# A change to a kernel

A Trainium2 kernel in Tile. Each change is traced through the code before it is run; then its result is given, and at the end why.

## The inputs

From the reference program:

~~~python
kernel_name = 'mk_gnn_resnorm_d1_gnn_r8_42d599'
_drawn_inputs = setup_inputs
def setup_inputs(seed: int=0):
    np.random.seed(seed)
    _w = jnp.asarray
    def _rec_inputs():
        import jax
        import jax.numpy as jnp
        _gk = jax.random.key(seed)
        x = -0.000202 + 1 * jax.random.normal(jax.random.fold_in(_gk, 1), (6250, 128), jnp.float32)
        src = jax.random.randint(jax.random.fold_in(_gk, 2), (100000,), 0, 6250, jnp.int32)
        dst = jnp.minimum((6250 * jax.random.uniform(jax.random.fold_in(_gk, 3), (100000,)) ** 2.0).astype(jnp.int32), 49999)
        _o = jnp.argsort(dst, stable=True)
        src = src[_o]
        dst = dst[_o]
        return (x, src, dst)
    x, src, dst = _rec_inputs()
    def _L0_gnn_setup():
        import jax, jax.numpy as jnp
        import numpy as np
        N_NODES = 6250
        N_EDGES = 100000
        NODE_DIM = 128
        HIDDEN = 256
        def _glorot(key, shape):
            fan_in, fan_out = (shape[0], shape[1])
            lim = np.sqrt(6.0 / (fan_in + fan_out)).astype(np.float32)
            return jax.random.uniform(key, shape, jnp.float32, -lim, lim)
        key = jax.random.key(seed)
        ks = jax.random.split(key, 12)
        node_features = jax.random.normal(ks[0], (N_NODES, NODE_DIM), jnp.float32)
        edge_index = jax.random.randint(ks[1], (2, N_EDGES), 0, N_NODES, jnp.int64)
        return {'node_features': node_features, 'edge_index': edge_index, 'Wm1': _glorot(ks[2], (2 * NODE_DIM, HIDDEN)), 'bm1': jnp.zeros((HIDDEN,), jnp.float32), 'Wm2': _glorot(ks[3], (HIDDEN, HIDDEN)), 'bm2': jnp.zeros((HIDDEN,), jnp.float32), 'Wm3': _glorot(ks[4], (HIDDEN, NODE_DIM)), 'bm3': jnp.zeros((NODE_DIM,), jnp.float32), 'Wn1': _glorot(ks[5], (2 * NODE_DIM, HIDDEN)), 'bn1': jnp.zeros((HIDDEN,), jnp.float32), 'Wn2': _glorot(ks[6], (HIDDEN, NODE_DIM)), 'bn2': jnp.zeros((NODE_DIM,), jnp.float32)}
    _L0_gnn_all = _L0_gnn_setup()
    _L0_gnn_in = {k: v for k, v in _L0_gnn_all.items() if k in ('Wm1', 'bm1', 'Wm2', 'bm2', 'Wm3', 'bm3', 'Wn1', 'bn1', 'Wn2', 'bn2')}
    del _L0_gnn_all
    return {'x': x, 'src': src, 'dst': dst, 'L0_gnn_Wm1': _L0_gnn_in['Wm1'], 'L0_gnn_bm1': _L0_gnn_in['bm1'], 'L0_gnn_Wm2': _L0_gnn_in['Wm2'], 'L0_gnn_bm2': _L0_gnn_in['bm2'], 'L0_gnn_Wm3': _L0_gnn_in['Wm3'], 'L0_gnn_bm3': _L0_gnn_in['bm3'], 'L0_gnn_Wn1': _L0_gnn_in['Wn1'], 'L0_gnn_bn1': _L0_gnn_in['bn1'], 'L0_gnn_Wn2': _L0_gnn_in['Wn2'], 'L0_gnn_bn2': _L0_gnn_in['bn2']}
def setup_inputs(seed=0):
    import zlib
    import numpy as np
    out = dict(_drawn_inputs(seed))
    spreads = {'L0_gnn_bm1': (0.0, 0.79),
     'L0_gnn_bm2': (0.0, 0.382),
     'L0_gnn_bm3': (0.0, 0.382),
     'L0_gnn_bn1': (0.0, 0.1),
     'L0_gnn_bn2': (0.0, 0.1)}
    factors = {}
    for name, (base, spread) in spreads.items():
        noise = np.random.default_rng([zlib.crc32(name.encode()), seed]).standard_normal(out[name].shape)
        drawn = base * np.exp(spread * noise) if base else spread * noise
        out[name] = jnp.asarray(drawn.astype(out[name].dtype))
    for name, factor in factors.items():
        out[name] = (out[name] * factor).astype(out[name].dtype)
    return out
~~~

## The kernel

This version passes the check below.

~~~python
from contextlib import ExitStack
import concourse.bass as bass
import concourse.tile as tile
from concourse import mybir
from concourse.bass import ds
from concourse.masks import make_identity
from concourse._compat import with_exitstack
F32 = mybir.dt.float32
F32R = mybir.dt.float32r
I32 = mybir.dt.int32
AF = mybir.ActivationFunctionType
ALU = mybir.AluOpType
AX = mybir.AxisListType
ENG = mybir.EngineType
PSUM = bass.MemoryType.PSUM
DRAM = bass.MemoryType.DRAM
P = 128
EPS = 1e-5
NONE = 16384
WN = 32
WB = 64
@with_exitstack
def kernel_body(
    ctx: ExitStack,
    tc: tile.TileContext,
    x: bass.AP,
    src: bass.AP,
    dst: bass.AP,
    wm1: bass.AP,
    bm1: bass.AP,
    wm2: bass.AP,
    bm2: bass.AP,
    wm3: bass.AP,
    bm3: bass.AP,
    wn1: bass.AP,
    bn1: bass.AP,
    wn2: bass.AP,
    bn2: bass.AP,
    out: bass.AP,
):
    nc = tc.nc
    N, D = x.shape
    E = src.shape[0]
    H = wm1.shape[1]
    HC = H // P
    GT = 4
    NW = 2
    WE = 2 * P
    GE = GT * P
    NG = -(-E // GE)
    NGF = E // GE
    LAST = E - NGF * GE
    LT = -(-LAST // P)
    NT = -(-N // P)
    NTF = N // P
    NPAD = -(-(N - 1 + WB) // 16) * 16
    R = NG // 2
    assert D == P and HC == 2 and NG == NGF + 1 and NG == 2 * R and R <= P
    assert LT == 2 and N < NONE and NT * P < NPAD and WB == 2 * WN
    const = ctx.enter_context(tc.tile_pool(name="const", bufs=1))
    dram = ctx.enter_context(tc.tile_pool(name="dram", bufs=1, space=DRAM))
    srcT = const.tile([P, NG, GT], I32, name="srcT")
    dloc = const.tile([P, NG, GT], F32, name="dloc")
    pbase = const.tile([P, NG, NW], F32, name="pbase")
    tilei = const.tile([1, NG * GT], I32, name="tilei")
    basei = const.tile([1, NG * NW], I32, name="basei")
    morei = const.tile([1, NG], I32, name="morei")
    groups_i = const.tile([1, 1], I32, name="groups_i")
    x_sb = const.tile([P, NT, D], F32, name="x_sb")
    xT = const.tile([P, NT * P], F32, name="xT")
    acc = const.tile([P, HC + 1, NPAD], F32, name="acc")
    atab = dram.tile([NT * P, H], F32, name="atab")
    btab = dram.tile([NPAD, H], F32, name="btab")
    rtab = dram.tile([NT * P], F32, name="rtab")
    ident = const.tile([P, P], F32, name="ident")
    make_identity(nc, ident)
    ones = const.tile([P, P], F32, name="ones")
    nc.vector.memset(ones, 1.0)
    iota_n = const.tile([P, 1, WN], F32, name="iota_n")
    nc.gpsimd.iota(iota_n, pattern=[[0, 1], [1, WN]], base=0, channel_multiplier=0,
                   allow_small_or_imprecise_dtypes=True)
    iota_p = const.tile([P, 1], F32, name="iota_p")
    for k in range(2):
        nc.gpsimd.iota(iota_p[k * WB:(k + 1) * WB, :], pattern=[[0, 1]], base=0,
                       channel_multiplier=1, allow_small_or_imprecise_dtypes=True)
    eps = const.tile([P, 1], F32, name="eps")
    nc.vector.memset(eps, EPS)
    def load_rows(eng, t, edges):
        row = 2 * GE
        full = E // row // 16 * 16
        eng.dma_start(t[:full, :], edges[: full * row].rearrange("(r e) -> r e", e=row))
        for r in range(full, R):
            n = min(row, E - r * row)
            eng.dma_start(t[r:r + 1, :n], edges[r * row:r * row + n].rearrange("(r e) -> r e", r=1))
    w1 = const.tile([P, 2, H], F32, name="w1")
    w2 = const.tile([P, HC, H], F32, name="w2")
    w3 = const.tile([P, HC, D], F32, name="w3")
    b1 = const.tile([P, HC], F32, name="b1")
    b2 = const.tile([P, HC], F32, name="b2")
    nb2 = const.tile([P, 1, H], F32, name="nb2")
    b3 = const.tile([P, 1], F32, name="b3")
    b23 = const.tile([P, 1], F32, name="b23")
    bu1 = const.tile([P, HC], F32, name="bu1")
    bu2 = const.tile([P, 1, D], F32, name="bu2")
    edge = ExitStack()
    ld = edge.enter_context(tc.tile_pool(name="ld", bufs=4, side="right"))
    with tc.tile_pool(name="prep", bufs=1) as prep, tc.tile_pool(
        name="brow", bufs=4
    ) as brow, tc.tile_pool(name="pp", bufs=4, space=PSUM) as pp, tc.tile_pool(
        name="pb", bufs=3, space=PSUM
    ) as pb:
        src_i = prep.tile([R, 2 * GE], I32, name="src_i")
        dst_i = prep.tile([R, 2 * GE], I32, name="dst_i", tag="dst_i")
        tail = E // (2 * GE) // 16 * 16
        nc.vector.memset(src_i[tail:, :], 0)
        nc.vector.memset(dst_i[tail:, :], NONE)
        with tc.high_priority():
            nc.scalar.dma_start(w1, wm1.rearrange("(k p) h -> p k h", p=P))
            load_rows(nc.scalar, dst_i, dst)
            load_rows(nc.gpsimd, src_i, src)
            with nc.allow_non_contiguous_dma(reason="a bias, one value a partition"):
                nc.gpsimd.dma_start(b1, bm1.rearrange("(c p) -> p c", p=P))
                nc.gpsimd.dma_start(b2, bm2.rearrange("(c p) -> p c", p=P))
                nc.gpsimd.dma_start(b3, bm3.rearrange("(c p) -> p c", p=P))
                nc.gpsimd.dma_start(bu1, bn1.rearrange("(c p) -> p c", p=P))
            nc.gpsimd.dma_start(nb2[:, 0, :], bm2.rearrange("(o h) -> o h", o=1).to_broadcast([P, H]))
            nc.gpsimd.dma_start(bu2[:, 0, :], bn2.rearrange("(o h) -> o h", o=1).to_broadcast([P, D]))
            t = 0
            for n in (2, 2, 4, 8, 8, 8, 8, 8):
                n = min(n, NTF - t)
                nc.sync.dma_start(
                    x_sb[:, t:t + n, :],
                    x[t * P:(t + n) * P, :].rearrange("(t p) d -> p t d", p=P),
                )
                t += n
            assert t == NTF
            nc.sync.dma_start(x_sb[:N - NTF * P, NTF, :], x[NTF * P:, :])
        nc.sync.dma_start(w2, wm2.rearrange("(k p) h -> p k h", p=P))
        nc.sync.dma_start(w3, wm3.rearrange("(k p) h -> p k h", p=P))
        nc.vector.memset(xT[:, N:], 0.0)
        PIECE = NPAD // 8
        for c in range(HC + 1):
            for k in range(8):
                nc.gpsimd.memset(acc[:, c, k * PIECE:(k + 1) * PIECE], 0.0)
        nc.sync.dma_start(btab[NT * P:, :], acc[:NPAD - NT * P, 0, :H])
        src_f = src_i.bitcast(F32).rearrange("r (s e) -> r s e", s=2)
        dst_f = prep.tile([R, 2, GE], F32, name="dst_f")
        nc.vector.tensor_copy(dst_f.rearrange("r s e -> r (s e)"), dst_i)
        nc.vector.tensor_copy(src_f.rearrange("r s e -> r (s e)"), src_i)
        RT, RP = 2 * GT, 2 * NW
        RW = RT + RP + 2
        lm = prep.tile([R, RW, 1], F32, name="lm")
        least = lm[:, :RT, 0]
        pairs = lm[:, RT:RT + RP, 0]
        most = prep.tile([R, RT], F32, name="most")
        real = prep.tile([R, 2, GE], F32, name="real", tag="dst_i")
        nc.vector.tensor_reduce(least, dst_f.rearrange("r s (j e) -> r (s j) e", j=GT), AX.X, ALU.min)
        nc.vector.tensor_scalar_min(least, least, float(N - 1))
        halves = [lm[:, k:RT:2, 0] for k in range(2)]
        nc.vector.tensor_tensor(pairs, halves[0], halves[1], op=ALU.min)
        for half in halves:
            nc.vector.scalar_tensor_tensor(half, pairs, float(WB - WN), half, op0=ALU.add, op1=ALU.min)
        nc.vector.scalar_tensor_tensor(real, dst_f, float(N), dst_f, op0=ALU.is_lt, op1=ALU.mult)
        nc.vector.tensor_reduce(most, real.rearrange("r s (j e) -> r (s j) e", j=GT), AX.X, ALU.max)
        span_i = prep.tile([R, RT], I32, name="span_i")
        nc.vector.tensor_tensor(most, most, least, op=ALU.max)
        nc.vector.tensor_sub(span_i, most, least)
        nc.vector.tensor_scalar(span_i, span_i, 5, None, op0=ALU.logical_shift_right)
        more = prep.tile([R, RT], F32, name="more")
        nc.vector.tensor_copy(more, span_i)
        nc.vector.tensor_reduce(lm[:, RT + RP:, 0], more.rearrange("r (s j) -> r s j", s=2), AX.X, ALU.max)
        order = ExitStack()
        order.enter_context(tc.manual_schedule(engines={ENG.PE}))
        FIRST = 12
        def table(t0, m, k, tab, eng):
            bt = brow.tile([P, 4, H], F32, name="bt")
            for i in range(0, m, 2):
                n = min(2, m - i)
                pbt = pb.tile([P, 2, H], F32, name="pbt")
                for a in range(n):
                    nc.tensor.matmul(pbt[:, a, :], xT[:, (t0 + i + a) * P:(t0 + i + a + 1) * P], w1[:, k, :],
                                     start=True, stop=True)
                if (t0 >= FIRST or k == 1) and (t0 + i) // 2 % 3:
                    nc.vector.tensor_copy(bt[:, i:i + n], pbt[:, :n])
                else:
                    nc.scalar.copy(bt[:, i:i + n], pbt[:, :n])
            eng.dma_start(tab[t0 * P:(t0 + m) * P, :].rearrange("(t p) h -> p t h", p=P), bt[:, :m, :])
        def turn(t0):
            m = min(4, NT - t0)
            pt = pp.tile([P, 4, P], F32, name="pt", tag="pp")
            for i in range(m):
                n = min(P, N - (t0 + i) * P)
                nc.tensor.transpose(pt[:, i, :n], x_sb[:n, t0 + i, :], ident[:n, :n])
            w = min(m * P, N - t0 * P)
            nc.scalar.copy(xT[:, t0 * P:t0 * P + w], pt.rearrange("p i n -> p (i n)")[:, :w])
        def a_rows(t0):
            if t0 + 4 < NT:
                turn(t0 + 4)
            table(t0, min(4, NT - t0), 0, atab, nc.sync)
        turn(0)
        for t0 in range(0, FIRST, 4):
            a_rows(t0)
        def spread_out(k, n):
            diag = prep.tile([R, GT, R], F32, name="diag", bufs=2)
            nc.vector.tensor_tensor(diag[:, :n], ident[:R, :R].rearrange("p (o r) -> p o r", o=1).to_broadcast([R, n, R]),
                                    lm[:, k:k + n].to_broadcast([R, n, R]), op=ALU.mult)
            spread = pp.tile([P, GT, R], F32, name="spread", tag="pp")
            nc.tensor.matmul(spread[:, :n], ones[:R, :], diag[:, :n], start=True, stop=True)
            return spread[:, :n]
        base = prep.tile([P, R, RT], F32, name="base")
        for k in range(2):
            spread = spread_out(k * GT, GT)
            nc.vector.tensor_copy(base[:, :, k * GT:(k + 1) * GT], spread.rearrange("p w r -> p r w"))
        nc.vector.tensor_copy(tilei, base[0:1].rearrange("p r w -> p (r w)"))
        spread = spread_out(RT, RP)
        nc.vector.tensor_copy(basei.rearrange("p (r w) -> p r w", w=RP), spread[0:1].rearrange("p w r -> p r w"))
        nc.vector.tensor_scalar(pbase.rearrange("p (r s) w -> p r (s w)", s=2), spread.rearrange("p w r -> p r w"),
                                iota_p, None, op0=ALU.add)
        spread = spread_out(RT + RP, 2)
        more_w = prep.tile([1, NG], F32, name="more_w")
        nc.vector.tensor_copy(more_w.rearrange("p (r w) -> p r w", w=2), spread[0:1].rearrange("p w r -> p r w"))
        nc.vector.tensor_copy(morei, more_w)
        most_more = prep.tile([1, 1], F32, name="most_more")
        nc.vector.tensor_reduce(most_more, more_w[:, :NGF], AX.X, ALU.max)
        nc.vector.tensor_scalar(groups_i, most_more, 1.0, float(NGF), op0=ALU.min, op1=ALU.mult)
        for s in range(2):
            ps = pp.tile([P, GT, R], F32, name="ps", tag="pp")
            pd = pp.tile([P, GT, R], F32, name="pd", tag="pp")
            for j in range(GT):
                nc.tensor.transpose(pd[:, j, :], dst_f[:, s, j * P:(j + 1) * P], ident[:R, :R])
                nc.tensor.transpose(ps[:, j, :], src_f[:, s, j * P:(j + 1) * P], ident[:R, :R])
            nc.vector.tensor_copy(
                srcT.rearrange("p (r s) j -> p s j r", s=2)[:, s], ps)
            nc.vector.tensor_sub(
                dloc.rearrange("p (r s) j -> p s j r", s=2)[:, s], pd,
                base[:, :, s * GT:(s + 1) * GT].rearrange("p r j -> p j r"))
        for t0 in range(FIRST, NT, 4):
            a_rows(t0)
        pb3 = pp.tile([P, 1], F32, name="pb3", tag="pp")
        for c in range(HC):
            nc.tensor.matmul(pb3, w3[:, c, :], b2[:, c:c + 1], start=(c == 0), stop=(c == HC - 1))
        nc.vector.tensor_add(b23, b3, pb3)
        nc.vector.tensor_scalar(nb2, nb2, -1.0, None, op0=ALU.mult)
        for t0 in range(0, NT, 4):
            table(t0, min(4, NT - t0), 1, btab, nc.scalar)
    dst_row = dst.rearrange("(o e) -> o e", o=1)
    late = ctx.enter_context(tc.tile_pool(name="late", bufs=1))
    wu1 = late.tile([P, 2, H], F32, name="wu1")
    wu2 = late.tile([P, HC, D], F32, name="wu2")
    nc.sync.dma_start(wu1, wn1.rearrange("(k p) h -> p k h", p=P))
    nc.sync.dma_start(wu2, wn2.rearrange("(k p) h -> p k h", p=P))
    with edge, tc.tile_pool(name="wk", bufs=2) as wk, tc.tile_pool(
        name="p1", bufs=4, space=PSUM
    ) as p1, tc.tile_pool(name="p2", bufs=2, space=PSUM) as p2, tc.tile_pool(
        name="pa", bufs=1, space=PSUM
    ) as pa, tc.tile_pool(name="pt", bufs=1, space=PSUM) as ptp:
        NH2 = 3
        h2s = [wk.tile([P, GT, H + 1], F32, name=f"h2_{i}", bufs=1) for i in range(NH2)]
        for t in h2s:
            nc.vector.memset(t[:, :, H:], 1.0)
        def fetch(g, idx, nt, firsts):
            ag = ld.tile([P, GT, H], F32, name="ag")
            for j in range(nt):
                nc.gpsimd.indirect_dma_start(
                    out=ag[:, j, :], out_offset=None, in_=atab[:, :],
                    in_offset=bass.IndirectOffsetOnAxis(ap=idx[:, j:j + 1], axis=0))
            db = ld.tile([P, GE], I32, name="db", bufs=3)
            if nt < GT:
                nc.vector.memset(db, NONE)
                nc.sync.dma_start(db[:, :LAST], dst_row[:, ds(g * GE, LAST)].to_broadcast([P, LAST]))
            else:
                nc.sync.dma_start(db, dst_row[:, ds(g * GE, GE)].to_broadcast([P, GE]))
            bw = ld.tile([P, NW, H], F32, name="bw", bufs=3)
            for w, first in enumerate(firsts):
                for k in range(2):
                    nc.sync.dma_start(bw[k * WB:(k + 1) * WB, w, :], btab[ds(first, WB), :])
            return ag, db, bw
        def hot(got, pb_cols, dl, nt):
            ag, db, bw = got
            nw = nt // 2
            bs = wk.tile([P, NW, H], F32R, name="bs")
            nc.scalar.copy(bs[:, :nw], bw[:, :nw])
            nc.vector.tensor_sub(bs[WB:, :nw], bw[WB:, :nw], bs[WB:, :nw].bitcast(F32))
            oht = wk.tile([P, GE], F32R, name="oht")
            for w in range(nw):
                edges = slice(w * WE, (w + 1) * WE)
                nc.vector.tensor_scalar(oht[:, edges], db[:, edges], pb_cols[:, w:w + 1], None, op0=ALU.is_equal)
            oh = wk.tile([P, GT, WN], F32, name="oh", bufs=3)
            nc.vector.tensor_tensor(oh[:, :nt, :], iota_n.to_broadcast([P, nt, WN]),
                                    dl.rearrange("p (j o) -> p j o", o=1).to_broadcast([P, nt, WN]),
                                    op=ALU.is_equal)
            return bs, oht, oh
        def first_layer(ag, bs, oht, nt):
            ne = nt * P
            phs = [p1.tile([P, GE], F32, name="ph") for _ in range(HC)]
            for c in range(HC):
                for j in range(nt):
                    nc.tensor.matmul(phs[c][:, j * P:(j + 1) * P], ag[:, j, c * P:(c + 1) * P], ident,
                                     is_transpose=True, start=(j == 0), stop=False,
                                     skip_group_check=True)
            for w in range(nt // 2):
                edges = slice(w * WE, (w + 1) * WE)
                for c in range(HC):
                    nc.tensor.matmul(phs[c][:, edges], bs[:, w, c * P:(c + 1) * P], oht[:, edges],
                                     start=False, stop=True, skip_group_check=True)
            h1 = wk.tile([P, HC, GE], F32, name="h1")
            for c in range(HC):
                nc.scalar.activation(h1[:, c, :ne], phs[c][:, :ne], AF.Relu, bias=b1[:, c:c + 1])
            return h1
        def second_layer(h1, h2, nt):
            for j0 in range(0, nt, 2):
                ph2 = p2.tile([P, 2, H], F32, name="ph2")
                for a in range(2):
                    for c in range(HC):
                        nc.tensor.matmul(ph2[:, a, :], h1[:, c, (j0 + a) * P:(j0 + a + 1) * P],
                                         w2[:, c, :], start=(c == 0), stop=(c == HC - 1))
                nc.vector.tensor_tensor(h2[:, j0:j0 + 2, :H], ph2, nb2.to_broadcast([P, 2, H]), op=ALU.max)
        def sums(oh, h2, nt):
            n = nt * WN
            pg = pa.tile([P, H + 1], F32, name="pg")
            for j in range(nt):
                nc.tensor.matmul(pg[j * WN:(j + 1) * WN, :], oh[:, j, :], h2[:, j, :],
                                 start=True, stop=True, skip_group_check=True)
            part = wk.tile([P, H + 1], F32, name="part")
            nc.scalar.copy(part[:n, :], pg[:n, :])
            return part
        def add_up(part, firsts, nt):
            n = nt * WN
            pt = ptp.tile([P, HC + 1, P], F32, name="pt")
            for c in range(HC + 1):
                rows = part[:n, c * P:(c + 1) * P] if c < HC else part[:n, H:].to_broadcast([n, P])
                nc.tensor.matmul(pt[:, c, :n], rows, ident[:n, :n], is_transpose=True,
                                 start=True, stop=True, skip_group_check=True)
            for j, first in enumerate(firsts):
                window = acc[:, :, ds(first, WN)]
                nc.vector.tensor_add(window, window, pt[:, :, j * WN:(j + 1) * WN])
        def load_bases(ap, n, engine):
            return [nc.values_load(
                ap[:, k:k + 1], engines=(engine,), min_val=0, max_val=N - 1,
                skip_runtime_bounds_check_because="the least of a window's destinations, or that "
                "and further windows, held to the nodes") for k in range(n)]
        x2 = x_sb
        def double(t):
            n = min(P, N - t * P)
            nc.vector.scalar_tensor_tensor(x2[:n, t, :], x_sb[:n, t, :], 2.0, bu2[:n, 0, :],
                                           op0=ALU.mult, op1=ALU.add)
        ahead = 2
        st = {}
        for i in range(NG + ahead + 2):
            if 4 <= i < 4 + NT:
                double(i - 4)
            if i < NG:
                nt = GT if i < NGF else LT
                firsts = load_bases(basei[0:1, i * NW:(i + 1) * NW], nt // 2, ENG.SP)
                st[i] = dict(nt=nt, got=fetch(i, srcT[:, i, :], nt, firsts))
            if True:
                g = i - ahead
                if 0 <= g < NG:
                    s = st[g]
                    bs, oht, s["oh"] = hot(s["got"], pbase[:, g, :], dloc[:, g, :s["nt"]], s["nt"])
                    s["firsts"] = load_bases(tilei[0:1, g * GT:(g + 1) * GT], s["nt"], ENG.DVE)
                    s["h1"] = first_layer(s["got"][0], bs, oht, s["nt"])
                k = g - 2
                if 0 <= k < NG:
                    s = st[k]
                    s["part"] = sums(s["oh"], s["h2"], s["nt"])
                m = g - 1
                if 0 <= m < NG:
                    s = st[m]
                    s["h2"] = h2s[m % NH2]
                    second_layer(s["h1"], s["h2"], s["nt"])
                if 0 <= k < NG:
                    s = st.pop(k)
                    add_up(s["part"], s["firsts"], s["nt"])
        order.close()
        def further(g, nt):
            more = nc.values_load(
                morei[0:1, ds(g, 1)], min_val=0, max_val=(N - 1) // WN,
                skip_runtime_bounds_check_because="the difference of two nodes over 32")
            with tc.For_i(0, more, 1):
                for t, by in ((basei[0:1, ds(g * NW, NW)], float(WN)), (tilei[0:1, ds(g * GT, GT)], float(WN)),
                              (pbase[:, ds(g, 1), :], float(WN)), (dloc[:, ds(g, 1), :], -float(WN))):
                    nc.vector.tensor_scalar(t, t, by, None, op0=ALU.add)
                idx = wk.tile([P, GT], I32, name="idx")
                nc.vector.tensor_copy(idx, srcT[:, ds(g, 1), :].rearrange("p o j -> p (o j)"))
                pbc = wk.tile([P, NW], F32, name="pbc")
                nc.vector.tensor_copy(pbc, pbase[:, ds(g, 1), :].rearrange("p o w -> p (o w)"))
                dl = wk.tile([P, GT], F32, name="dl")
                nc.vector.tensor_copy(dl, dloc[:, ds(g, 1), :].rearrange("p o j -> p (o j)"))
                bi = wk.tile([1, NW], I32, name="bi")
                nc.vector.tensor_scalar_min(bi, basei[0:1, ds(g * NW, NW)], float(N - 1))
                ti = wk.tile([1, GT], I32, name="ti")
                nc.vector.tensor_scalar_min(ti, tilei[0:1, ds(g * GT, GT)], float(N - 1))
                got = fetch(g, idx, nt, load_bases(bi, nt // 2, ENG.SP))
                bs, oht, oh = hot(got, pbc, dl[:, :nt], nt)
                h1 = first_layer(got[0], bs, oht, nt)
                second_layer(h1, h2s[0], nt)
                add_up(sums(oh, h2s[0], nt), load_bases(ti, nt, ENG.DVE), nt)
        groups = nc.values_load(
            groups_i[0:1, 0:1], min_val=0, max_val=NGF,
            skip_runtime_bounds_check_because="0 or the number of groups, by its computation")
        with tc.For_i(0, groups, 1) as g:
            further(g, GT)
        further(NGF, LT)
    NB = 4 * P
    with tc.tile_pool(name="nd", bufs=2) as nd, tc.tile_pool(name="nr", bufs=1) as nr, tc.tile_pool(
        name="pm", bufs=2, space=PSUM
    ) as pm, tc.tile_pool(name="pu", bufs=4, space=PSUM) as pu, tc.tile_pool(
        name="po", bufs=2, space=PSUM
    ) as po:
        NC = NT * P // P
        rcol = nr.tile([P, NC], F32, name="rcol")
        nc.sync.dma_start(rcol, acc[0:1, HC, :NT * P].rearrange("o (p n) -> o p n", n=NC))
        nc.vector.tensor_scalar_max(rcol, rcol, 1.0)
        nc.vector.reciprocal(rcol, rcol)
        nc.sync.dma_start(rtab.rearrange("(p n) -> p n", n=NC), rcol)
        rrow = rtab.rearrange("(o n) -> o n", o=1)
        for n0 in range(0, N, NB):
            w = min(NB, N - n0)
            nodes = slice(n0, n0 + w)
            rc = nd.tile([P, NB], F32, name="rc", bufs=4)
            nc.sync.dma_start(rc[:, :w], rrow[:, nodes].to_broadcast([P, w]))
            some = nd.tile([P, NB], F32, name="some")
            nc.vector.tensor_scalar_min(some[:, :w], acc[:, HC, nodes], 1.0)
            mean = nd.tile([P, HC, NB], F32, name="mean")
            for c in range(HC):
                nc.vector.tensor_mul(mean[:, c, :w], acc[:, c, nodes], rc[:, :w])
            puts = []
            for c in range(HC):
                put = pu.tile([P, NB], F32, name="put")
                nc.tensor.matmul(put[:, :w], wu1[:, 0, c * P:(c + 1) * P], xT[:, nodes], start=True, stop=False)
                puts.append(put)
            pmt = pm.tile([P, NB], F32, name="pmt")
            for c in range(HC):
                nc.tensor.matmul(pmt[:, :w], w3[:, c, :], mean[:, c, :w], start=(c == 0), stop=(c == HC - 1))
            agg = some
            nc.vector.scalar_tensor_tensor(agg[:, :w], some[:, :w], b23, pmt[:, :w],
                                           op0=ALU.mult, op1=ALU.add)
            u = nd.tile([P, HC, NB], F32, name="u")
            for c in range(HC):
                nc.tensor.matmul(puts[c][:, :w], wu1[:, 1, c * P:(c + 1) * P], agg[:, :w], start=False, stop=True)
                nc.scalar.activation(u[:, c, :w], puts[c][:, :w], AF.Relu, bias=bu1[:, c:c + 1])
            k = -(-w // P)
            r = min(P, w)
            t0 = n0 // P
            pot = po.tile([P, 4, D], F32, name="pot")
            for i in range(k):
                for c in range(HC):
                    nc.tensor.matmul(pot[:r, i, :], u[:, c, i * P:i * P + r], wu2[:, c, :],
                                     start=(c == 0), stop=(c == HC - 1))
            y = nd.tile([P, 4, D], F32, name="y")
            nc.vector.tensor_add(y[:r, :k, :], x2[:r, t0:t0 + k, :], pot[:r, :k, :])
            st = nd.tile([P, 4, 6], F32, name="st")
            mv = nd.tile([P, 4, 2], F32, name="mv")
            for i in range(k):
                nc.vector.bn_stats(st[:r, i, :], y[:r, i, :])
                nc.vector.bn_aggr(mv[:r, i, :], st[:r, i, :])
            sd = nd.tile([P, 4], F32, name="sd")
            nc.scalar.activation(sd[:r, :k], mv[:r, :k, 1], AF.Sqrt, bias=eps[:r])
            rs = nd.tile([P, 4], F32, name="rs")
            nc.vector.reciprocal(rs[:r, :k], sd[:r, :k])
            sh = nd.tile([P, 4], F32, name="sh")
            nc.vector.scalar_tensor_tensor(sh[:r, :k], mv[:r, :k, 0], -1.0, rs[:r, :k],
                                           op0=ALU.mult, op1=ALU.mult)
            o = nd.tile([P, 4, D], F32, name="o")
            for i in range(k):
                nc.scalar.activation(o[:r, i, :], y[:r, i, :], AF.Identity, bias=sh[:r, i:i + 1],
                                     scale=rs[:r, i:i + 1])
            if r == P:
                nc.sync.dma_start(out[nodes, :].rearrange("(t p) d -> p t d", p=P), o[:, :k, :])
            else:
                nc.sync.dma_start(out[nodes, :], o[:r, 0, :])
_INS = ['x', 'src', 'dst', 'L0_gnn_Wm1', 'L0_gnn_bm1', 'L0_gnn_Wm2', 'L0_gnn_bm2', 'L0_gnn_Wm3',
        'L0_gnn_bm3', 'L0_gnn_Wn1', 'L0_gnn_bn1', 'L0_gnn_Wn2', 'L0_gnn_bn2']
_OUTS = [((6250, 128), 'float32')]
def kernel(**inputs):
    import numpy as _np
    import concourse.bacc as _bacc
    import concourse.tile as _tile
    from concourse import mybir as _mybir
    from concourse.bass_utils import run_bass_kernel_spmd as _run
    nc = _bacc.Bacc("TRN2", target_bir_lowering=False, num_devices=1)
    arrays, args = {}, []
    for name in _INS:
        a = _np.ascontiguousarray(inputs[name])
        arrays[f"in_{name}_dram"] = a
        args.append(nc.dram_tensor(f"in_{name}_dram", a.shape, _mybir.dt.from_np(a.dtype), kind="ExternalInput").ap())
    for i, (shape, dtype) in enumerate(_OUTS):
        dt = _mybir.dt.from_np(_np.dtype(dtype))
        args.append(nc.dram_tensor(f"out_{i}_dram", shape, dt, kind="ExternalOutput").ap())
    with _tile.TileContext(nc) as tc:
        kernel_body(tc, *args)
    r = _run(nc, [arrays], core_ids=[0])
    got = tuple(r.results[0][f"out_{i}_dram"] for i in range(len(_OUTS)))
    return got[0]
~~~

## The check

Each version is built for the chip and then run in the instruction-level simulator with its race detector on. The run must end, and the outputs must be finite and agree with the reference within bounds. A version can fail by a data race, a semaphore race, a deadlock, NaN or inf, wrong values, a read of memory that it has not written, or a refusal by the build. The simulator fills memory that was never written with NaN and refuses most reads of bytes that still belong to an earlier tile. Tile gives a tile its slot at its first write; tiles of one tag take their slots in the order in which the code first writes them, while other ready work may be reordered; a deadlock over slots is found when the kernel is built.

## Change 1, to the kernel above

~~~diff
--- before.py
+++ after.py
@@ -6,7 +6,6 @@
 from concourse.masks import make_identity
 from concourse._compat import with_exitstack
 F32 = mybir.dt.float32
-F32R = mybir.dt.float32r
 I32 = mybir.dt.int32
 AF = mybir.ActivationFunctionType
 ALU = mybir.AluOpType
@@ -18,7 +17,6 @@
 EPS = 1e-5
 NONE = 16384
 WN = 32
-WB = 64
 @with_exitstack
 def kernel_body(
     ctx: ExitStack,
@@ -44,8 +42,6 @@
     H = wm1.shape[1]
     HC = H // P
     GT = 4
-    NW = 2
-    WE = 2 * P
     GE = GT * P
     NG = -(-E // GE)
     NGF = E // GE
@@ -53,17 +49,16 @@
     LT = -(-LAST // P)
     NT = -(-N // P)
     NTF = N // P
-    NPAD = -(-(N - 1 + WB) // 16) * 16
+    NPAD = -(-(N - 1 + WN) // 16) * 16
     R = NG // 2
     assert D == P and HC == 2 and NG == NGF + 1 and NG == 2 * R and R <= P
-    assert LT == 2 and N < NONE and NT * P < NPAD and WB == 2 * WN
+    assert LT == 2 and N < NONE and NT * P < NPAD and GT * WN == P
     const = ctx.enter_context(tc.tile_pool(name="const", bufs=1))
     dram = ctx.enter_context(tc.tile_pool(name="dram", bufs=1, space=DRAM))
     srcT = const.tile([P, NG, GT], I32, name="srcT")
     dloc = const.tile([P, NG, GT], F32, name="dloc")
-    pbase = const.tile([P, NG, NW], F32, name="pbase")
+    pbase = const.tile([P, NG], F32, name="pbase")
     tilei = const.tile([1, NG * GT], I32, name="tilei")
-    basei = const.tile([1, NG * NW], I32, name="basei")
     morei = const.tile([1, NG], I32, name="morei")
     groups_i = const.tile([1, 1], I32, name="groups_i")
     x_sb = const.tile([P, NT, D], F32, name="x_sb")
@@ -80,8 +75,8 @@
     nc.gpsimd.iota(iota_n, pattern=[[0, 1], [1, WN]], base=0, channel_multiplier=0,
                    allow_small_or_imprecise_dtypes=True)
     iota_p = const.tile([P, 1], F32, name="iota_p")
-    for k in range(2):
-        nc.gpsimd.iota(iota_p[k * WB:(k + 1) * WB, :], pattern=[[0, 1]], base=0,
+    for k in range(GT):
+        nc.gpsimd.iota(iota_p[k * WN:(k + 1) * WN, :], pattern=[[0, 1]], base=0,
                        channel_multiplier=1, allow_small_or_imprecise_dtypes=True)
     eps = const.tile([P, 1], F32, name="eps")
     nc.vector.memset(eps, EPS)
@@ -147,19 +142,14 @@
         dst_f = prep.tile([R, 2, GE], F32, name="dst_f")
         nc.vector.tensor_copy(dst_f.rearrange("r s e -> r (s e)"), dst_i)
         nc.vector.tensor_copy(src_f.rearrange("r s e -> r (s e)"), src_i)
-        RT, RP = 2 * GT, 2 * NW
-        RW = RT + RP + 2
+        RT = 2 * GT
+        RW = RT + 2
         lm = prep.tile([R, RW, 1], F32, name="lm")
         least = lm[:, :RT, 0]
-        pairs = lm[:, RT:RT + RP, 0]
         most = prep.tile([R, RT], F32, name="most")
         real = prep.tile([R, 2, GE], F32, name="real", tag="dst_i")
         nc.vector.tensor_reduce(least, dst_f.rearrange("r s (j e) -> r (s j) e", j=GT), AX.X, ALU.min)
         nc.vector.tensor_scalar_min(least, least, float(N - 1))
-        halves = [lm[:, k:RT:2, 0] for k in range(2)]
-        nc.vector.tensor_tensor(pairs, halves[0], halves[1], op=ALU.min)
-        for half in halves:
-            nc.vector.scalar_tensor_tensor(half, pairs, float(WB - WN), half, op0=ALU.add, op1=ALU.min)
         nc.vector.scalar_tensor_tensor(real, dst_f, float(N), dst_f, op0=ALU.is_lt, op1=ALU.mult)
         nc.vector.tensor_reduce(most, real.rearrange("r s (j e) -> r (s j) e", j=GT), AX.X, ALU.max)
         span_i = prep.tile([R, RT], I32, name="span_i")
@@ -168,7 +158,7 @@
         nc.vector.tensor_scalar(span_i, span_i, 5, None, op0=ALU.logical_shift_right)
         more = prep.tile([R, RT], F32, name="more")
         nc.vector.tensor_copy(more, span_i)
-        nc.vector.tensor_reduce(lm[:, RT + RP:, 0], more.rearrange("r (s j) -> r s j", s=2), AX.X, ALU.max)
+        nc.vector.tensor_reduce(lm[:, RT:, 0], more.rearrange("r (s j) -> r s j", s=2), AX.X, ALU.max)
         order = ExitStack()
         order.enter_context(tc.manual_schedule(engines={ENG.PE}))
         FIRST = 12
@@ -212,11 +202,11 @@
             spread = spread_out(k * GT, GT)
             nc.vector.tensor_copy(base[:, :, k * GT:(k + 1) * GT], spread.rearrange("p w r -> p r w"))
         nc.vector.tensor_copy(tilei, base[0:1].rearrange("p r w -> p (r w)"))
-        spread = spread_out(RT, RP)
-        nc.vector.tensor_copy(basei.rearrange("p (r w) -> p r w", w=RP), spread[0:1].rearrange("p w r -> p r w"))
-        nc.vector.tensor_scalar(pbase.rearrange("p (r s) w -> p r (s w)", s=2), spread.rearrange("p w r -> p r w"),
-                                iota_p, None, op0=ALU.add)
-        spread = spread_out(RT + RP, 2)
+        for j in range(GT):
+            quarter = slice(j * WN, (j + 1) * WN)
+            nc.vector.tensor_scalar(pbase[quarter].rearrange("p (r s) -> p r s", s=2), base[quarter, :, j::GT],
+                                    iota_p[quarter], None, op0=ALU.add)
+        spread = spread_out(RT, 2)
         more_w = prep.tile([1, NG], F32, name="more_w")
         nc.vector.tensor_copy(more_w.rearrange("p (r w) -> p r w", w=2), spread[0:1].rearrange("p w r -> p r w"))
         nc.vector.tensor_copy(morei, more_w)
@@ -259,54 +249,57 @@
         for t in h2s:
             nc.vector.memset(t[:, :, H:], 1.0)
         def fetch(g, idx, nt, firsts):
-            ag = ld.tile([P, GT, H], F32, name="ag")
+            ag = ld.tile([P, GT, H], F32, name="ag", bufs=5)
             for j in range(nt):
                 nc.gpsimd.indirect_dma_start(
                     out=ag[:, j, :], out_offset=None, in_=atab[:, :],
                     in_offset=bass.IndirectOffsetOnAxis(ap=idx[:, j:j + 1], axis=0))
-            db = ld.tile([P, GE], I32, name="db", bufs=3)
+            db = ld.tile([P, P], I32, name="db")
             if nt < GT:
                 nc.vector.memset(db, NONE)
-                nc.sync.dma_start(db[:, :LAST], dst_row[:, ds(g * GE, LAST)].to_broadcast([P, LAST]))
+                for j in range(nt):
+                    n = min(P, LAST - j * P)
+                    nc.sync.dma_start(db[j * WN:(j + 1) * WN, :n],
+                                      dst_row[:, ds(g * GE + j * P, n)].to_broadcast([WN, n]))
             else:
-                nc.sync.dma_start(db, dst_row[:, ds(g * GE, GE)].to_broadcast([P, GE]))
-            bw = ld.tile([P, NW, H], F32, name="bw", bufs=3)
-            for w, first in enumerate(firsts):
-                for k in range(2):
-                    nc.sync.dma_start(bw[k * WB:(k + 1) * WB, w, :], btab[ds(first, WB), :])
+                edges = dst_row[:, ds(g * GE, GE)].rearrange("o (j e) -> j o e", e=P)
+                nc.sync.dma_start(db, edges.to_broadcast([GT, WN, P]))
+            bw = ld.tile([P, H], F32, name="bw")
+            for j, first in enumerate(firsts):
+                nc.sync.dma_start(bw[j * WN:(j + 1) * WN, :], btab[ds(first, WN), :])
             return ag, db, bw
-        def hot(got, pb_cols, dl, nt):
-            ag, db, bw = got
-            nw = nt // 2
-            bs = wk.tile([P, NW, H], F32R, name="bs")
-            nc.scalar.copy(bs[:, :nw], bw[:, :nw])
-            nc.vector.tensor_sub(bs[WB:, :nw], bw[WB:, :nw], bs[WB:, :nw].bitcast(F32))
-            oht = wk.tile([P, GE], F32R, name="oht")
-            for w in range(nw):
-                edges = slice(w * WE, (w + 1) * WE)
-                nc.vector.tensor_scalar(oht[:, edges], db[:, edges], pb_cols[:, w:w + 1], None, op0=ALU.is_equal)
-            oh = wk.tile([P, GT, WN], F32, name="oh", bufs=3)
+        def hot(db, pb_col, dl, nt):
+            oht = wk.tile([P, P], F32, name="oht", bufs=4)
+            nc.vector.tensor_scalar(oht, db, pb_col, None, op0=ALU.is_equal)
+            oh = wk.tile([P, GT, WN], F32, name="oh", bufs=6)
             nc.vector.tensor_tensor(oh[:, :nt, :], iota_n.to_broadcast([P, nt, WN]),
                                     dl.rearrange("p (j o) -> p j o", o=1).to_broadcast([P, nt, WN]),
                                     op=ALU.is_equal)
-            return bs, oht, oh
-        def first_layer(ag, bs, oht, nt):
-            ne = nt * P
-            phs = [p1.tile([P, GE], F32, name="ph") for _ in range(HC)]
-            for c in range(HC):
-                for j in range(nt):
-                    nc.tensor.matmul(phs[c][:, j * P:(j + 1) * P], ag[:, j, c * P:(c + 1) * P], ident,
-                                     is_transpose=True, start=(j == 0), stop=False,
-                                     skip_group_check=True)
-            for w in range(nt // 2):
-                edges = slice(w * WE, (w + 1) * WE)
+            return oht, oh
+        def first_layers(parts):
+            banks = []
+            for ag, bw, oht, js, h1 in parts:
                 for c in range(HC):
-                    nc.tensor.matmul(phs[c][:, edges], bs[:, w, c * P:(c + 1) * P], oht[:, edges],
-                                     start=False, stop=True, skip_group_check=True)
-            h1 = wk.tile([P, HC, GE], F32, name="h1")
-            for c in range(HC):
-                nc.scalar.activation(h1[:, c, :ne], phs[c][:, :ne], AF.Relu, bias=b1[:, c:c + 1])
-            return h1
+                    ph = p1.tile([P, GE], F32, name="ph")
+                    banks.append((ph, c, ag, bw, oht, js))
+                    for k, j in enumerate(js):
+                        nc.tensor.matmul(ph[:, k * P:(k + 1) * P], ag[:, j, c * P:(c + 1) * P], ident,
+                                         is_transpose=True, start=(k == 0), stop=False,
+                                         skip_group_check=True)
+            for r in range(GT):
+                for b, (ph, c, ag, bw, oht, js) in enumerate(banks):
+                    j = (r + b) % GT
+                    if j in js:
+                        k = js.index(j)
+                        rows = slice(j * WN, (j + 1) * WN)
+                        nc.tensor.matmul(ph[:, k * P:(k + 1) * P], bw[rows, c * P:(c + 1) * P], oht[rows, :],
+                                         start=False, stop=True, skip_group_check=True)
+            for k, (ag, bw, oht, js, h1) in enumerate(parts):
+                for c in range(HC):
+                    nc.scalar.activation(h1[:, c, js[0] * P:(js[-1] + 1) * P], banks[k * HC + c][0][:, :len(js) * P],
+                                         AF.Relu, bias=b1[:, c:c + 1])
+        def new_h1():
+            return wk.tile([P, HC, GE], F32, name="h1", bufs=4)
         def second_layer(h1, h2, nt):
             for j0 in range(0, nt, 2):
                 ph2 = p2.tile([P, 2, H], F32, name="ph2")
@@ -344,56 +337,67 @@
             n = min(P, N - t * P)
             nc.vector.scalar_tensor_tensor(x2[:n, t, :], x_sb[:n, t, :], 2.0, bu2[:n, 0, :],
                                            op0=ALU.mult, op1=ALU.add)
-        ahead = 2
         st = {}
-        for i in range(NG + ahead + 2):
-            if 4 <= i < 4 + NT:
-                double(i - 4)
-            if i < NG:
-                nt = GT if i < NGF else LT
-                firsts = load_bases(basei[0:1, i * NW:(i + 1) * NW], nt // 2, ENG.SP)
-                st[i] = dict(nt=nt, got=fetch(i, srcT[:, i, :], nt, firsts))
-            if True:
-                g = i - ahead
+        for i in range(R + 3):
+            if 2 <= i < 2 + NT:
+                double(i - 2)
+            if i < R:
+                for g in (2 * i, 2 * i + 1):
+                    nt = GT if g < NGF else LT
+                    firsts = load_bases(tilei[0:1, g * GT:(g + 1) * GT], nt, ENG.SP)
+                    st[g] = dict(nt=nt, got=fetch(g, srcT[:, g, :], nt, firsts))
+            g0 = 2 * (i - 1)
+            if 0 <= g0 < NG:
+                parts = []
+                for g in (g0, g0 + 1):
+                    s = st[g]
+                    ag, db, bw = s.pop("got")
+                    oht, s["oh"] = hot(db, pbase[:, g:g + 1], dloc[:, g, :s["nt"]], s["nt"])
+                    s["firsts"] = load_bases(tilei[0:1, g * GT:(g + 1) * GT], s["nt"], ENG.DVE)
+                    s["h1"] = new_h1()
+                    parts.append((ag, bw, oht, list(range(s["nt"])), s["h1"]))
+                first_layers(parts)
+            def second(g):
                 if 0 <= g < NG:
                     s = st[g]
-                    bs, oht, s["oh"] = hot(s["got"], pbase[:, g, :], dloc[:, g, :s["nt"]], s["nt"])
-                    s["firsts"] = load_bases(tilei[0:1, g * GT:(g + 1) * GT], s["nt"], ENG.DVE)
-                    s["h1"] = first_layer(s["got"][0], bs, oht, s["nt"])
-                k = g - 2
-                if 0 <= k < NG:
-                    s = st[k]
+                    s["h2"] = h2s[g % NH2]
+                    second_layer(s["h1"], s["h2"], s["nt"])
+            def sum_up(g):
+                if 0 <= g < NG:
+                    s = st[g]
                     s["part"] = sums(s["oh"], s["h2"], s["nt"])
-                m = g - 1
-                if 0 <= m < NG:
-                    s = st[m]
-                    s["h2"] = h2s[m % NH2]
-                    second_layer(s["h1"], s["h2"], s["nt"])
-                if 0 <= k < NG:
-                    s = st.pop(k)
+            def add(g):
+                if 0 <= g < NG:
+                    s = st.pop(g)
                     add_up(s["part"], s["firsts"], s["nt"])
+            add(g0 - 4)
+            sum_up(g0 - 3)
+            second(g0 - 2)
+            add(g0 - 3)
+            second(g0 - 1)
+            sum_up(g0 - 2)
+        assert not st
         order.close()
         def further(g, nt):
             more = nc.values_load(
                 morei[0:1, ds(g, 1)], min_val=0, max_val=(N - 1) // WN,
                 skip_runtime_bounds_check_because="the difference of two nodes over 32")
             with tc.For_i(0, more, 1):
-                for t, by in ((basei[0:1, ds(g * NW, NW)], float(WN)), (tilei[0:1, ds(g * GT, GT)], float(WN)),
-                              (pbase[:, ds(g, 1), :], float(WN)), (dloc[:, ds(g, 1), :], -float(WN))):
+                for t, by in ((tilei[0:1, ds(g * GT, GT)], float(WN)), (pbase[:, ds(g, 1)], float(WN)),
+                              (dloc[:, ds(g, 1), :], -float(WN))):
                     nc.vector.tensor_scalar(t, t, by, None, op0=ALU.add)
                 idx = wk.tile([P, GT], I32, name="idx")
                 nc.vector.tensor_copy(idx, srcT[:, ds(g, 1), :].rearrange("p o j -> p (o j)"))
-                pbc = wk.tile([P, NW], F32, name="pbc")
-                nc.vector.tensor_copy(pbc, pbase[:, ds(g, 1), :].rearrange("p o w -> p (o w)"))
+                pbc = wk.tile([P, 1], F32, name="pbc")
+                nc.vector.tensor_copy(pbc, pbase[:, ds(g, 1)])
                 dl = wk.tile([P, GT], F32, name="dl")
                 nc.vector.tensor_copy(dl, dloc[:, ds(g, 1), :].rearrange("p o j -> p (o j)"))
-                bi = wk.tile([1, NW], I32, name="bi")
-                nc.vector.tensor_scalar_min(bi, basei[0:1, ds(g * NW, NW)], float(N - 1))
                 ti = wk.tile([1, GT], I32, name="ti")
                 nc.vector.tensor_scalar_min(ti, tilei[0:1, ds(g * GT, GT)], float(N - 1))
-                got = fetch(g, idx, nt, load_bases(bi, nt // 2, ENG.SP))
-                bs, oht, oh = hot(got, pbc, dl[:, :nt], nt)
-                h1 = first_layer(got[0], bs, oht, nt)
+                ag, db, bw = fetch(g, idx, nt, load_bases(ti, nt, ENG.SP))
+                oht, oh = hot(db, pbc, dl[:, :nt], nt)
+                h1 = new_h1()
+                first_layers([(ag, bw, oht, js, h1) for js in ([0, 1], [2, 3]) if js[-1] < nt])
                 second_layer(h1, h2s[0], nt)
                 add_up(sums(oh, h2s[0], nt), load_bases(ti, nt, ENG.DVE), nt)
         groups = nc.values_load(
~~~

### Trace

1. Hunks in order.
- Constants: `F32R`, `WB`, `NW`, `WE`, `basei` go; `NPAD` uses `WN`; `pbase` becomes `[P, NG]`.
- `iota_p`: four pieces of 32 partitions.
- `lm`: `RW` = 10, no pairs.
- `pbase` is written per quarter from `base`.
- `fetch`: `ag` bufs 5; `db` `[P, P]` and `bw` `[P, H]` take the `ld` pool's 4.
- `hot`: fp32 `oht`, bufs 4; `oh` bufs 6.
- `first_layers`: four `ph` banks of `p1` (bufs 4), K=32 matmuls on row tiles; `h1` bufs 4.
- Main loop: two groups a trip, new order of `add`, `sum_up`, `second`.
- `further`: `ti` feeds both engines; `first_layers` gets two parts for a full group, one for the last.

2. Numbers. NG=196, NGF=195, LAST=160, LT=2, NT=49, R=98. NPAD = ceil(6281/16)·16 = 6288, above NT·P = 6272; PIECE = 786, 8·786 = 6288. The tail DMA zeroes `btab` rows 6272..6287. The furthest window is 6249+32 = 6281, inside both `btab` and `acc`.

3. Prep. `lm[:, RT:, 0]` is columns 8..9, read by `spread_out(RT, 2)`. `base[quarter, :, j::GT]` picks columns j and j+4, that is s=0,1 for tile j; the destination index (r s) is g = 2r+s. `base` has all 128 partitions written from `spread`. Output, input and pointer `iota_p[quarter]` start on the same partition. So `pbase[p, g]` = least(g, p//32) + p%32, and all 196 columns are written.

4. `fetch`, full group. The source is `[4, 32, 128]` with step 0 in the middle; `db` partition 32j+w gets tile j's 128 destinations, each destination element named once. Last group: the memset to NONE, then n=128 for j=0 and n=32 for j=1, ending at 99840+128+32 = 100000. `bw` rows 64..127 stay unwritten there; the guard `if j in js` with js=[0,1] keeps matmuls on rows 0..63. `oht` reads all of `db`, which the memset covers.

5. Values. `oht[32j+w, e]` = 1 where dst equals least_j + w, and `bw[32j+w]` is `btab[least_j + w]`; the K=32 product adds B[dst] to edge e's column. Edges outside the window get no B term, and their `oh` row is zero. `further` moves `tilei`, `pbase`, `dloc` by 32 together. A clamped `ti` implies unclamped base ≥ N−1; at exactly 6249 both agree, above it no real edge matches. Padding edges carry 16384: `dloc` after at most 195 shifts is at least 16384−6249−6240 > 31. The arithmetic holds.

6. Accumulation bits. In each bank, `start=(k == 0)` on the first fp32 transpose clears the bank; k=1..3 overwrite and set; the Trainium skill's page PSUM — Partial Sum Buffer records that an fp32 transpose sets its bits. The later `start=False` matmuls add. M=128, so all four quadrants are covered, and no other start lands in that bank between.

7. Slots under the fixed PE order. Does `ag` with five slots deadlock? Trip i fetches 2i, 2i+1; ag(2i+1) needs ag(2i−4) released, read by transposes in trip i−1. `db`, `bw`, `oht`, `h1` of group g need g−4: `bw` and `oht` freed by earlier `first_layers`; h1(g0) needs second(g0−4), trip i−1. oh(g0+1) with six needs oh(g0−5), read by `sum_up(g0 - 3)` of trip i−1. `part` (2 slots): part(g0−3) needs add(g0−5), trip i−1; part(g0−2) needs `add(g0 - 4)`, earlier in the trip. `ph` of trip i waits only on the activations of trip i−1. Every release precedes the waiting write in program order.

8. `h2s` rotation, g0=10: sum_up(7) reads h2s[1]; second(8) writes h2s[2], last read by sum_up(5); second(9) writes h2s[0], read by sum_up(6) at the end of the trip before; sum_up(8) reads h2s[2]. Nothing is overwritten early. End: i=98 (g0=194) runs the last first layer; i=99 runs second(194), second(195), sum_up(194); i=100 (g0=198) runs add(194), sum_up(195), add(195). `st` is empty. `double` covers t=0..48 at i=2..50.

9. Space per partition, edge phase, in bytes. `acc` 75456 (384 less), `x_sb` and `xT` 50176, `srcT`, `dloc`, `tilei` 9408, `pbase`, `morei` about 1600, weights 5120, `nb2`, `bu2`, `ident`, `ones` 2560, small tiles about 500: 144,800. `late` 3072. `ld`: 20480+2048+4096 = 26624 against 28672 before. `wk`: h2 12,400, oht 2048, oh 3072, h1 16384, part 2100: about 36,100, roughly as before. Total near 210,600 against roughly 212,000 before; it shrinks. PSUM stays at 4+2+1+1 banks.

10. Row tiles and banks. The same PSUM page warns that matmuls from different row tiles must not access one bank at the same time, and that software must synchronise them. The new matmuls have both operands at partition 32j, so row tile j, and write all four quadrants. Main loop, j=(r+b)%4: round 0 is bank0/tile0, bank1/tile1, bank2/tile2, bank3/tile3; round 1 is bank0/tile1, bank1/tile2, bank2/tile3, bank3/tile0. Bank0 is written by tile 0 and, four instructions on, by tile 1.

11. What keeps those two apart? The page TensorE: Matmul & The Clock Gate says matmuls start and end in program order, but those on distinct row groups overlap. The fifth matmul (bank0, tile1) shares its tile with the second; if same-tile matmuls serialise, it starts after the second ends, hence after the first. That implied chain holds through full rounds. No semaphore carries it: same-engine matmuls into one PSUM tile get queue order only.

12. Last pair, groups 194 and 195: banks 2, 3 have js=[0,1]. Sequence: (b0,t0),(b1,t1); (b0,t1),(b1,t2),(b3,t0); (b0,t2),(b1,t3),(b2,t0),(b3,t1); (b0,t3),(b1,t0),(b2,t1). (b0,t1) follows (b1,t1), closed by the chain. (b1,t2) is the first matmul on tile 2 in this call and follows (b1,t1) with only (b0,t1) between: it can start as soon as (b0,t1) starts, which is after (b1,t1) ends. (b0,t2) starts after (b1,t2), which ends after (b0,t1). (b1,t3) starts no earlier than (b0,t2), so after (b1,t2) ends. (b3,t1) against (b3,t0): (b2,t0) lies between. (b0,t3) follows (b1,t3); (b1,t0) starts after (b0,t3) starts; (b2,t1) follows (b3,t1), itself later than (b2,t0). Each closes by the chain alone.

13. `further` comes after `order.close()`, so the PE order is no longer pinned. Its order as written for nt=2 is (b0,t0),(b1,t1),(b0,t1),(b1,t0); a reordering that puts (b0,t0) beside (b0,t1) breaks the chain. These bodies run only if a tile spans 32 nodes; the sparsest region has about 8 edges a node, 16 nodes a tile, so `more` is very likely 0 and they never execute.

14. Weighing. Values, first writes, slots and space close on printed lines. The riskiest access is `nc.tensor.matmul(ph[:, k * P:(k + 1) * P], bw[rows, ...], oht[rows, :], start=False, ...)`, writes from several row tiles into one bank. In the executed loop `j = (r + b) % GT` under `manual_schedule` separates them, by implication and without a semaphore; a detector that does not credit that chain would report a bank conflict. No fault is certain; a pass is expected by a narrow margin, with a PSUM race the main alternative.

Verdict before the run: it passes the check (chance of passing: 56 in 100).

### Result

The version failed with a data race.

~~~text
PsumBankConflict: PSUM bank conflict (core 0): PE WRITE(ph_760) and the earlier PE WRITE(ph_760) both use PSUM bank 0, partitions 0-31, and nothing orders them: the earlier instruction is PE instruction #185 and engine PE is only synchronized with PE instructions through #168. PSUM collision: two Tensor Engine matmuls from different row tiles (stationary operands at SBUF partitions 0 and 32, tiling mode 32x128) write the same PSUM bank quadrant (partitions 0-127 and 0-127) without ordering. The PE array runs different row tiles of one tiling mode concurrently; on trn2 this is NRT error 1004 (PSUM_COLLISION) at 4 or more fp32 columns per matmul and silently wrong sums at 1-2 columns.
Prior Instruction I-780 :  PE Matmult wait:S[DVE_49]>=83 out=[dt.float32@ph_760_set:[[512, 128], [1, 128]]] in=[dt.float32@oht_726_set:[[128, 32], [1, 128]], dt.float32@bw_625_set:[[256, 32], [1, 128]]] start_tensor_calc=False stop_tensor_calc=True tile_size=(32, 128) tile_position=(0, 0) 
Current Instruction I-784 :  PE Matmult out=[dt.float32@ph_760_set+128:[[512, 128], [1, 128]]] in=[dt.float32@oht_726_set+4096:[[128, 32], [1, 128]], dt.float32@bw_625_set+8192:[[256, 32], [1, 128]]] start_tensor_calc=False stop_tensor_calc=True tile_size=(32, 128) tile_position=(32, 0) 
~~~

## Trying a fix

Steps 10 and 11 named it: I-780 (row tile 0, PE #185) and I-784 (row tile 32) write `ph_760`, bank 0, while PE is synchronized only through #168. The repair keys each `ph` by `j`, which also covers step 13's unpinned `further`.

~~~diff
--- before.py
+++ after.py
@@ -279,23 +279,23 @@
         def first_layers(parts):
             banks = []
-            for ag, bw, oht, js, h1 in parts:
-                for c in range(HC):
+            for j in range(GT):
+                cells = [(ag, bw, oht, h1, c) for ag, bw, oht, js, h1 in parts if j in js for c in range(HC)]
+                if cells:
                     ph = p1.tile([P, GE], F32, name="ph")
-                    banks.append((ph, c, ag, bw, oht, js))
-                    for k, j in enumerate(js):
+                    banks.append((ph, j, cells))
+                    for k, (ag, bw, oht, h1, c) in enumerate(cells):
                         nc.tensor.matmul(ph[:, k * P:(k + 1) * P], ag[:, j, c * P:(c + 1) * P], ident,
                                          is_transpose=True, start=(k == 0), stop=False,
                                          skip_group_check=True)
-            for r in range(GT):
-                for b, (ph, c, ag, bw, oht, js) in enumerate(banks):
-                    j = (r + b) % GT
-                    if j in js:
-                        k = js.index(j)
+            for k in range(2 * HC):
+                for ph, j, cells in banks:
+                    if k < len(cells):
+                        ag, bw, oht, h1, c = cells[k]
                         rows = slice(j * WN, (j + 1) * WN)
                         nc.tensor.matmul(ph[:, k * P:(k + 1) * P], bw[rows, c * P:(c + 1) * P], oht[rows, :],
                                          start=False, stop=True, skip_group_check=True)
-            for k, (ag, bw, oht, js, h1) in enumerate(parts):
-                for c in range(HC):
-                    nc.scalar.activation(h1[:, c, js[0] * P:(js[-1] + 1) * P], banks[k * HC + c][0][:, :len(js) * P],
+            for ph, j, cells in banks:
+                for k, (ag, bw, oht, h1, c) in enumerate(cells):
+                    nc.scalar.activation(h1[:, c, j * P:(j + 1) * P], ph[:, k * P:(k + 1) * P],
                                          AF.Relu, bias=b1[:, c:c + 1])
         def new_h1():
~~~

Each `ph` now receives one row tile between its transposes and its activations, and ScalarE's reads separate successive owners of a bank. Two groups times two halves fill four 128-column cells, one bank; four tiles fit `p1`, and space is unchanged. A full trip has sixteen activations instead of four, with `h1` first writes in the same order. The remaining risk is a later fault the stopped run hid, such as a transpose and a row-tile matmul sharing a bank. Chance of passing: 85 in 100.

The patched version passed the check.

The run confirms that the reported bank conflict is gone and that the outputs agree with the reference; the patched version was not run on a chip. The patch cures the fault: `ph` is now kept per `j`, so no wait between row tiles is needed. It gives up the activations over all four `j` at once, with 128-column ones instead. `further` uses the same helper, so it is mended too, and no other printed place needs it.

## Why change 1 failed

The rule comes from the message and the Trainium skill's page PSUM — Partial Sum Buffer: different row tiles of one tiling mode must not write one bank × quadrant together, and software has to order them. In the first layer the kernel before the change contracted over all 128 partitions, so no row tiles shared a bank there. That page reports error 1004 on trn2 for such writes when they overlap; whether writes four instructions apart overlap on a chip is not run.

The trace in hindsight. Step 10 found the reported pair: "Bank0 is written by tile 0 and, four instructions on, by tile 1." Step 11 went wrong with "if same-tile matmuls serialise, it starts after the second ends". The condition was never tested. The Trainium skill's page TensorE: Matmul & The Clock Gate gives program order of starts and ends, and says one matmul's drain overlaps the next one's fill, so a start in program order need not wait for the earlier matmul's end. Step 11 itself noted "No semaphore carries it", and the printed loop has no other engine's instruction between the rounds; `manual_schedule` fixes only issue order. Every closure in step 12 rests on that chain and falls with it. So does step 14's claim that the rotation under `manual_schedule` "separates them".

Step 13's hazard in `further` is the same fault, and it needs no reordering: the order as written already puts tiles 0 and 1 into one bank with no wait.

In step 9, `wk` is not "roughly as before": its large tiles take 35,896 bytes against 32,312. The total still shrinks.

To carry over. When a change slices matmul operands at partitions 32j so that they run on row tiles, list for each PSUM bank the row tiles that write it. Two row tiles of one tiling mode in one bank × quadrant need a wait or an explicit drain between them, or separate banks; issue order and a few matmuls in between do not count as ordering.
